# A change to a kernel

A Trainium2 kernel in raw Bass. Each change is traced through the code before it is run; then its result is given, and at the end why.

## The inputs

From the reference program:

~~~python
kernel_name = 'mk_early_fusion_d1_tok_img768_r4_8b5317'
~~~

The reference program's inputs, by name, type and shape:

~~~text
x: float32 [32, 3, 224, 224]
txt: float32 [32, 128, 192]
L0_tok_pl_w: float32 [192, 3, 16, 16]
L0_tok_pl_b: float32 [192]
L0_tok_pl_dw: float32 [192, 1, 3, 3]
L0_tok_pl_pw: float32 [192, 192, 1, 1]
L0_tok_pl_pwb: float32 [192]
L0_tok_pg_w1: float32 [192, 768, 1, 1]
L0_tok_pg_b1: float32 [192]
L0_tok_pg_dw: float32 [192, 1, 3, 3]
L0_tok_pg_pw: float32 [192, 192, 1, 1]
L0_tok_pg_pwb: float32 [192]
L0_tok_pg_w2: float32 [192, 192, 1, 1]
L0_tok_pg_b2: float32 [192]
L0_tok_alpha: float32 [1, 192, 1, 1]
L0_tok_f1_dw: float32 [192, 1, 3, 3]
L0_tok_f1_pw: float32 [192, 192, 1, 1]
L0_tok_f1_pwb: float32 [192]
L0_tok_f2_dw: float32 [192, 1, 3, 3]
L0_tok_f2_pw: float32 [192, 192, 1, 1]
L0_tok_f2_pwb: float32 [192]
L0_tok_f3_dw: float32 [192, 1, 3, 3]
L0_tok_f3_pw: float32 [192, 192, 1, 1]
L0_tok_f3_pwb: float32 [192]
L0_tok_ln_g: float32 [192]
L0_tok_ln_b: float32 [192]
L0_tok_cls: float32 [1, 1, 192]
L0_attn_qw1: float32 [192, 192]
L0_attn_qb1: float32 [192]
L0_attn_qw2: float32 [192, 192]
L0_attn_qb2: float32 [192]
L0_attn_kw1: float32 [192, 192]
L0_attn_kb1: float32 [192]
L0_attn_kw2: float32 [192, 192]
L0_attn_kb2: float32 [192]
L0_attn_vw1: float32 [192, 192]
L0_attn_vb1: float32 [192]
L0_attn_vw2: float32 [192, 192]
L0_attn_vb2: float32 [192]
L0_attn_ln_w: float32 [192]
L0_attn_ln_b: float32 [192]
L0_ffn_w_in: float32 [1024, 192]
L0_ffn_g_in: float32 [192]
L0_ffn_w_out: float32 [192, 512]
L0_ffn_g_out: float32 [512]
~~~

## The kernel

This version passes the check below. Parts that the changes do not touch are left out, as marked.

~~~python
import concourse.bass as bass
from concourse import mybir
from contextlib import ExitStack
F32 = mybir.dt.float32
BF16 = mybir.dt.bfloat16
F16 = mybir.dt.float16
ALU = mybir.AluOpType
ACT = mybir.ActivationFunctionType
AXX = mybir.AxisListType.X
P = 128
D = 192
DB = D - P
IMAGES, SIDE, PATCH, CHANNELS = 32, 14, 16, 3
PAIRS = IMAGES // 2
N_PATCH = SIDE * SIDE
N_TXT = 128
T = 1 + N_PATCH + N_TXT
TILES = 3
ROWS = [P, P, T - 2 * P]
K_EMBED = CHANNELS * PATCH * PATCH
KC = K_EMBED // P
# ... lines 22 to 27 stand in the diff
MAGIC_H = MAGIC + 0x6600
TAPS = 9
B_SUMS = 5
# ... lines 31 to 36 left out
ACC_B = 1 + N_PATCH
VECTORS = ["pl_b", "pl_pwb", "pg_b1", "pg_pwb", "pg_b2", "alpha", "f1_pwb", "f2_pwb",
           "qb1", "kb1", "vb1", "qb2", "kb2"]
# ... lines 40 to 50 stand in the diff
E_LAYERS, H_LAYERS = 2, 3
PW_G, PW_W2, PW_L = range(3)
# ... lines 53 to 65 stand in the diff
        def sb(name, shape, dt=F32):
            return ctx.enter_context(nc.sbuf_tensor(name, shape, dt))
        def sem(name):
            return ctx.enter_context(nc.semaphore(name))
        w_sq = sb("w_sq", [P, len(SQUARES), 6, P])
        w_f3 = sb("w_f3", [P, 3, D])
        w_v2 = sb("w_v2", [P, 3, D])
# ... lines 73 to 76 left out
        c_col = sb("c_col", [P, COLS])
        c_row = sb("c_row", [P, len(BROADS), D])
        c_gout = sb("c_gout", [P, HID])
        c_mask = sb("c_mask", [P, SEAM + 6])
        c_id = sb("c_id", [P, P])
# ... lines 82 to 88 left out
        c_ones = sb("c_ones", [P, P])
# ... lines 90 to 102 left out
        rs_tok, nm_tok = sb("rs_tok", [P, 4]), sb("nm_tok", [P, 4])
        h_sb = sb("h_sb", [P, NT, D])
        hb_sb = sb("hb_sb", [P, NT, D])
# ... lines 106 to 114 stand in the diff
        y_sb = sb("y_sb", [P, NT, D])
        st_a = sb("st_a", [P, NT, 6])
        mv_a = sb("mv_a", [P, NT, 2])
# ... lines 118 to 126 left out
        r1 = sb("r1", [P, NT, 2 * P])
# ... lines 128 to 130 left out
        y_f = sb("y_f", [P, HID])
        sq_f = sb("sq_f", [P, HID])
        yg = sb("yg", [P, HID])
        r2 = sb("r2", [P, HID])
# ... lines 135 to 138 left out
        bank = [ctx.enter_context(nc.psum_tensor(f"bank{i}", [P, 512], F32)) for i in range(8)]
        pAcc, pA, pB, pE = bank[0], bank[1], bank[2], bank[3]
        pT = [bank[4], bank[5]]
# ... lines 142 to 144 left out
        s_early = sem("s_early")
        s_cst = sem("s_cst")
        s_zero = sem("s_zero")
        s_gate = sem("s_gate")
        s_abs = sem("s_abs")
        s_abs2 = sem("s_abs2")
        s_wq = sem("s_wq")
        s_fold = sem("s_fold")
        s_foldev = sem("s_foldev")
        x_loaded = sem("x_loaded")
        emb_full, emb_out = sem("emb_full"), sem("emb_out")
        e_tap, h_tap = sem("e_tap"), sem("h_tap")
        e_mul, h_mul = sem("e_mul"), sem("h_mul")
        e_sum, h_sum = sem("e_sum"), sem("h_sum")
        e_pw, h_pw = sem("e_pw"), sem("h_pw")
        g_act, glob_saved, loc_saved, f1_act = sem("g_act"), sem("glob_saved"), sem("loc_saved"), sem("f1_act")
        h_mixed, r_added = sem("h_mixed"), sem("r_added")
        z_step = sem("z_step")
        z_aff = sem("z_aff")
        tok_h, cls_put, txt_loaded = sem("tok_h"), sem("cls_put"), sem("txt_loaded")
        ln1 = sem("ln1")
        hb_done = sem("hb_done")
        stats_seen = sem("stats_seen")
# ... lines 168 to 173 stand in the diff
        f1s = sem("f1s")
        f_tr1, f_xq, f_in, f_th, f_y = sem("f_tr1"), sem("f_xq"), sem("f_in"), sem("f_th"), sem("f_y")
        f_ss, f_yg, f_s2, f_tr2, f_yq = sem("f_ss"), sem("f_yg"), sem("f_s2"), sem("f_tr2"), sem("f_yq")
        f_o, f_out = sem("f_o"), sem("f_out")
        rs_z, rs_1, rs_o, rs_f, rr_f, rr_h = (sem(x) for x in ("rs_z", "rs_1", "rs_o", "rs_f", "rr_f", "rr_h"))
        f_e = sem("f_e")
        r1_ready, r2_ready = sem("r1_ready"), sem("r2_ready")
        stored = [sem("stored0"), sem("stored1")]
        def colA(name):
            i = 2 * VECTORS.index(name)
            return c_col[:, i:i + 1]
        def colB(name, lo=0, hi=P):
            i = 2 * VECTORS.index(name) + 1
            return c_col[lo:hi, i:i + 1]
# ... lines 188 to 209 left out
        def tok_cols(t):
            return slice(t * P, t * P + ROWS[t])
# ... lines 212 to 221 left out
                return e_sum, (pair * E_LAYERS + layer) * B_SUMS
            return h_sum, (pair * H_LAYERS + layer - F1_) * B_SUMS
        HALF = (slice(0, DB), slice(DB, P))
# ... lines 225 to 239 stand in the diff
                turn(it, it % 2, [0 <= it - k < PAIRS for k in range(DEPTH)])
        block = ctx.enter_context(nc.Block())
        @block.sync
        def _(sp):
            def load_x(pair):
                if not first(pair):
                    sp.wait_ge(emb_full, pair * EMBS)
                sp.dma_start(x_sb[:].rearrange("p k n -> p (k n)"), xt[pair]).then_inc(x_loaded, 16)
            def store(f, n):
                img, t = n // TILES, n % TILES
                sp.wait_ge(f_out, f * NT + n + 1)
                sp.dma_start(out[f * 2 + img, tok_cols(t), :],
                             o_sb[n % 2][0:ROWS[t], :]).then_inc(stored[n % 2], 16)
            def load_txt(b):
# ... lines 254 to 256 left out
                for img in range(2):
                    sp.dma_start(h_sb[ROWS[2]:P, img * TILES + 1, :],
                                 txt[b * 2 + img, 0:P - ROWS[2], :]).then_inc(txt_loaded, 16)
                    sp.dma_start(h_sb[0:ROWS[2], img * TILES + 2, :],
                                 txt[b * 2 + img, P - ROWS[2]:N_TXT, :]).then_inc(txt_loaded, 16)
            def load_cls(b):
                sp.wait_ge(tok_h, (b + 1) * 2)
                for img in range(2):
                    sp.dma_start(h_sb[0:1, img * TILES, :], cls).then_inc(cls_put, 16)
# ... lines 266 to 280 left out
            for dst, src in EARLY:
                sp.dma_start(dst, src).then_inc(s_early, 16)
            load_x(0)
            for dst, src in CONSTS:
                sp.dma_start(dst, src).then_inc(s_cst, 16)
            sp.wait_ge(s_zero, N_ZERO)
# ... lines 287 to 290 left out
        def _(pe):
            mm = nc.tensor.matmul
            def square(i, chunks, dstA, dstB, n, after):
# ... lines 294 to 300 left out
                mm(dstB, w[:, BB, :], chunks[2], start=False, stop=True).then_inc(after, 1)
# ... lines 302 to 317 left out
            def took(a, u):
                if u < U_V2:
                    pe.wait_ge(at_act, a * ACT_UNITS + u + 1)
                elif u < U_SC:
                    pe.wait_ge(v_ready, a * TILES + u - U_V2 + 1)
                elif u < U_Y:
                    pe.wait_ge(sc_masked, a * 2 + u - U_SC + 1)
                else:
                    pe.wait_ge(at_act, a * ACT_UNITS + u - (UNITS - ACT_UNITS) + 1)
            def unit_free(a, u):
                if u >= 2:
                    took(a, u - 2)
                elif not first(a):
                    took(a - 1, UNITS + u - 2)
            def mlp_wide(a, name, u0, src):
                w = w_sq[:, SQUARES.index(name)]
                dst = [pT[(u0 + c) % 2][:, 0:T] for c in range(2)]
                for c in range(2):
# ... lines 336 to 341 stand in the diff
            def mlp_half(a, name, u0, src):
                w = w_sq[:, SQUARES.index(name)]
                dst = pT[(u0 + 2) % 2][:, 0:T]
                unit_free(a, u0 + 2)
                for c in range(2):
                    mm(dst[HALF[c]], w[:, AB0 + c, HALF[c]], src[:, c, :], start=True, stop=False)
                mm(dst, w[:, BB, :], src[:, 2, :], start=False, stop=True).then_inc(at_full, 1)
            def transposes(a, t):
                unit_free(a, U_XT + t)
                pe.wait_ge(x_normed, a * TILES + t + 1)
                n = ROWS[t]
                for j, c in enumerate((0, 2, 1)):
                    done = nc.tensor.transpose(pT[(U_XT + t) % 2][:, c * P:c * P + n],
                                               xh[0:n, t, j * P:(j + 1) * P], c_id[0:n, 0:n])
                done.then_inc(at_full, 1)
            def values(a, t):
                unit_free(a, U_V2 + t)
                if t == 0:
                    took(a, U_V1 + 2)
                n = ROWS[t]
                for img in range(2):
                    dst = pT[(U_V2 + t) % 2][0:n, img * D:(img + 1) * D]
# ... lines 364 to 381 stand in the diff
                    pe.wait_ge(sc_masked, (a + 1) * 2)
                n2 = ROWS[2]
                u, parts = Y_UNITS[i]
                unit_free(a, u)
                for j, (img, t) in enumerate(parts):
                    dst = pT[u % 2][0:ROWS[t], j * D:(j + 1) * D]
                    if t == 0:
                        done = mm(dst, sc0[:, img, 0:P], v_sb[:, 0, img, :], start=True, stop=True)
                    elif t == 1:
                        mm(dst, sc1[:, img, 0:P], v_sb[:, 1, img, :], start=True, stop=False)
                        done = mm(dst, sc0[:, img, P:2 * P], v_sb[:, 0, img, :], start=False, stop=True)
                    else:
                        mm(dst, sc2[0:n2, img, :], v_sb[0:n2, 2, img, :], start=True, stop=False)
                        done = mm(dst, sc1[:, img, P:P + n2], v_sb[:, 1, img, :], start=False, stop=True)
                done.then_inc(at_full, 1)
            def rounded_token_transposes(f, n):
                m = ROWS[n % TILES]
                if n == 0 and first(f):
                    pe.wait_ge(s_wq, WQ_STEPS)
# ... lines 401 to 443 left out
            def layer_G(a):
                if first(a):
                    pe.wait_ge(s_cst, ALL_CONSTS)
# ... lines 447 to 459 left out
            def layer_F1(b):
# ... lines 461 to 463 left out
                pointwise(SQUARES.index("f1_pw"), *acc_chunks(F1_), h_pw)
            def layer_F2(b):
# ... lines 466 to 468 left out
                pointwise(SQUARES.index("f2_pw"), *acc_chunks(F2_), h_pw)
            def layer_F3(b, img):
# ... lines 471 to 474 left out
                for t, m in ((0, P), (1, ROWS[2])):
                    lo = t * P
                    dst = (pA, pB)[img][0:m, t * D:(t + 1) * D]
# ... lines 478 to 483 stand in the diff
                mm(pGT[:, 0:3], c_ones[:, :], c_ws[:, 0:3], start=True, stop=True).then_inc(s_abs2, 1)
# ... lines 485 to 504 stand in the diff
                if on[6]:
                    rounded_hidden_transposes(it - 6, 5)
# ... lines 507 to 513 stand in the diff
                    values(it - 4, 0)
                if on[5]:
                    rounded_token_transposes(it - 5, 1)
                if on[4]:
                    values(it - 4, 1)
                if on[5]:
# ... lines 520 to 527 stand in the diff
                    embed_chunk(it - 1, EMB_LA, range(0, 2))
                if on[5]:
                    ffn_out(it - 5, 0)
                if on[4]:
# ... lines 532 to 557 left out
                    embed_chunk(it, EMB_BB, range(0, 2))
                if on[5]:
                    ffn_in(it - 5, 3)
# ... lines 561 to 566 stand in the diff
                    embed_chunk(it, EMB_BB, range(2, 4))
                if on[3]:
                    mlp_wide(it - 3, "qw1", U_Q1, xT)
# ... lines 570 to 575 left out
                if on[3]:
                    mlp_half(it - 3, "qw1", U_Q1, xT)
# ... lines 578 to 607 left out
            for c in range(CHANNELS):
                for half in range(2):
                    dst = bank[n % 2]
# ... lines 611 to 620 left out
        def _(act):
            go = nc.scalar.activation
            def embed_out(pair, m):
                act.wait_ge(emb_full, pair * EMBS + m + 1)
                if m == EMB_BB:
                    if not first(pair):
                        act.wait_ge(e_mul, pair * E_LAYERS * 2)
                    for img in range(2):
                        o = slice(img * DB, (img + 1) * DB)
                        go(inner_B(padB[0], o.start, o.stop), grid(img_cols(pE, img)[DB:P]), ACT.Gelu,
                           bias=colB("pg_b1", DB, P))
                        done = go(inner_B(padB[1], o.start, o.stop), grid(img_cols(pE, img)[0:DB]), ACT.Gelu,
                                  bias=colB("pl_b", 0, DB))
                else:
# ... lines 635 to 637 left out
                    for img in range(2):
                        done = go(inner_A(padA[layer], img), grid(img_cols(pE, img)), ACT.Gelu, bias=colA(name))
                done.then_inc(emb_out, 1)
            def took(a, u):
                act.wait_ge(at_full, a * UNITS + u + 1)
            def mlp_out(a, u0, dst, name, func, c):
# ... lines 644 to 662 stand in the diff
                    act.wait_ge(h2_ready, a)
                u, parts = Y_UNITS[i]
                took(a, u)
                n = ROWS[parts[0][1]]
                src = pT[u % 2][0:n, 0:2 * D].rearrange("p (j d) -> p j d", j=2)
                lo, hi = (img * TILES + t for img, t in parts)
                go(y_sb[0:n, lo:hi + 1:hi - lo, :], src, ACT.Copy).then_inc(at_act, 1)
# ... lines 670 to 690 left out
            def input_norm(a, t):
                if t == 0:
                    act.wait_ge(rs_1, a * 2 + 2)
                    if not first(a):
                        act.wait_ge(at_full, (a - 1) * UNITS + U_XT + 3)
                m = ROWS[t]
                for n, at, lo, hi in ((t, 0, 0, D), (TILES + t, 2 * P, 0, P), (TILES + t, D, P, D)):
                    done = go(xh[0:m, t, at:at + hi - lo], h_sb[0:m, n, lo:hi], ACT.Identity,
                              bias=nm_a[0:m, n:n + 1], scale=rs_a[0:m, n:n + 1])
                done.then_inc(x_normed, 1)
            def output_norm(a, img):
                act.wait_ge(rs_o, a * 2 + 2)
                for n in range(img * TILES, (img + 1) * TILES):
                    m = ROWS[n % TILES]
                    done = go(y_sb[0:m, n, :], y_sb[0:m, n, :], ACT.Identity,
                              bias=nm_y[0:m, n:n + 1], scale=rs_y[0:m, n:n + 1])
                done.then_inc(y_normed, 1)
            def token_norm(it):
                act.wait_ge(rs_z, it * 2 + 2)
                for img, t, m in CELLS:
                    c = t * 2 + img
                    done = go(z_tok[0:m, t, img, :], z_tok[0:m, t, img, :], ACT.Identity,
                              bias=nm_tok[0:m, c:c + 1], scale=rs_tok[0:m, c:c + 1])
                done.then_inc(z_normed, 1)
            def round_tokens(f, par, n):
                if n == 0:
                    act.wait_ge(f1s, (f + 1) * F1_STEPS)
# ... lines 718 to 720 left out
                go(r1[0:m, n, 0:D], w_g[0:m, n, :], ACT.Copy, scale=sm[par][0:m, 8, n:n + 1],
                   bias=MAGIC_H).then_inc(r1_ready, 1)
            def round_hidden(f, n):
                m = ROWS[n % TILES]
                act.wait_ge(f_s2, (f * NT + n + 1) * S2_STEPS)
                go(r2[0:m, :], yg[0:m, :], ACT.Copy, scale=s2[0:m, 6:7], bias=MAGIC_H).then_inc(r2_ready, 1)
            def rounded_hidden(f, n):
# ... lines 728 to 731 left out
                src = pUP16[:, 0:4 * P].rearrange("p (c n) -> p c n", c=4)
                go(yq[:, :, 0:m], src[:, :, 0:m], ACT.Copy, bias=-HALF_BIAS).then_inc(f_yq, 1)
            def rounded_tokens(f, n):
                m = ROWS[n % TILES]
                act.wait_ge(f_tr1, f * NT + n + 1)
                src = pGT16[:, 0:2 * P].rearrange("p (c n) -> p c n", c=2)
                go(xq[:, :, 0:m], src[:, :, 0:m], ACT.Copy, bias=-HALF_BIAS).then_inc(f_xq, 1)
            def gate_tanh(f, n, par):
                m = ROWS[n % TILES]
                act.wait_ge(f_in, f * NT + n + 1)
                go(th[0:m, :], pGT[0:m, :], ACT.Tanh, scale=sm[par][0:m, 9, n:n + 1]).then_inc(f_th, 1)
            def mean_square(f, n, par):
                m = ROWS[n % TILES]
                act.wait_ge(f_y, (f * NT + n + 1) * 2)
                go(sq_f[0:m, :], y_f[0:m, :], ACT.Square, accum_out=s2[0:m, 0:1]).then_inc(f_ss, 1)
                act.wait_ge(f_ss, f * NT + n + 1)
                go(s2[0:m, 1:2], s2[0:m, 0:1], ACT.Copy, scale=sm[par][0:m, 11, n:n + 1], bias=RMS_EPS).then_inc(f_e, 1)
            def weight_sums():
                act.wait_ge(s_cst, ALL_CONSTS)
# ... lines 751 to 754 left out
            def glob_out(it):
# ... lines 756 to 759 left out
                go(g2B[:, :], pB[:, 0:N_PATCH], ACT.Gelu, bias=colB("pg_pwb")).then_inc(g_act, 1)
            def mix_out(it):
                if first(it):
                    act.wait_ge(s_gate, GATE_STEPS)
# ... lines 764 to 769 left out
            def loc_out(it):
# ... lines 771 to 774 left out
                go(locB[:, :], pB[:, 0:N_PATCH], ACT.Identity, bias=c_gate[:, 9:10]).then_inc(loc_saved, 1)
            def f1_out(it):
# ... lines 777 to 781 left out
                go(inner_B(padB[2]), grid(pB[:, 0:N_PATCH]), ACT.Relu, bias=colB("f1_pwb")).then_inc(f1_act, 1)
            def turn(it, par, on):
# ... lines 784 to 878 left out
                if on[3]:
                    mlp_out(it - 3, U_V1, hv, "vb1", ACT.Gelu, 1)
# ... lines 881 to 884 left out
                if on[3]:
                    mlp_out(it - 3, U_V1, hv, "vb1", ACT.Gelu, 2)
# ... lines 887 to 889 left out
                    mean_square(it - 5, 5, odd)
                    rounded_hidden(it - 5, 4)
                if on[4]:
# ... lines 893 to 911 stand in the diff
                if on[5]:
                    round_hidden(it - 5, 5)
# ... lines 914 to 920 stand in the diff
                    products(it - 1, F1_, range(2, 3))
                if on[4]:
                    round_tokens(it - 4, par, 2)
                    round_tokens(it - 4, par, 3)
# ... lines 925 to 931 stand in the diff
                    rounded_hidden(it - 5, 5)
                if on[4]:
# ... lines 934 to 940 stand in the diff
                    round_tokens(it - 4, par, 5)
                    rounded_tokens(it - 4, 1)
                if on[2]:
# ... lines 944 to 991 left out
            act.wait_ge(s_zero, N_ZERO)
            i = 2 * VECTORS.index("alpha")
            go(c_gate[:, 0:2], c_col[:, i:i + 2], ACT.Tanh).then_inc(s_gate, 1)
            for n in range(KC):
                act.wait_ge(s_fold, n + 1)
                go(w_emb[:, n, EMB_GA, :], bank[n % 2][:, 0:P], ACT.Copy)
                go(w_emb[:, n, EMB_BB, DB:P], bank[n % 2][:, P:D], ACT.Copy).then_inc(s_foldev, 1)
            all_turns(turn)
        @block.vector
        def _(dve):
            v = nc.vector
            def hidden_round(j, f, n, par):
# ... lines 1004 to 1011 left out
                elif j == 1:
                    dve.wait_ge(rr_h, f * NT + n + 1)
                    v.tensor_scalar(c2, e, sm[par][0:m, 10, n:n + 1], None, ALU.mult).then_inc(f_s2, 1)
                elif j == 2:
                    dve.wait_ge(f_s2, base + 2)
                    v.tensor_scalar(mm_, mx, c2, Q_EPS, ALU.mult, ALU.max).then_inc(f_s2, 1)
                elif j == 3:
                    dve.wait_ge(f_s2, base + 3)
                    v.reciprocal(inv, mm_).then_inc(f_s2, 1)
                    v.tensor_scalar(dq2[n % 2][0:m, :], mm_, c_ws[0:m, 9:10], None, ALU.mult).then_inc(f_s2, 1)
                else:
                    dve.wait_ge(f_s2, base + 4)
                    v.tensor_scalar(qs, inv, 127.0, c2, ALU.mult, ALU.mult).then_inc(f_s2, 1)
            def taps(pair, s, *ks):
# ... lines 1026 to 1028 left out
                for k in ks:
                    if k == 0:
# ... lines 1031 to 1049 left out
                        v.tensor_scalar(grid(run), tap_view(pad, ROWS_A, k), tapcol(s, 0, k), None,
                                        ALU.mult).then_inc(tap, 1)
                    else:
# ... lines 1053 to 1059 left out
                        v.scalar_tensor_tensor(grid(acc if k == TAPS - 1 else run), tap_view(pad, ROWS_A, k),
                                               tapcol(s, 0, k), grid(run), ALU.mult, ALU.add).then_inc(tap, 1)
            def mix(it):
# ... lines 1063 to 1069 left out
                v.scalar_tensor_tensor(inner_B(padB[2]), grid(pB[:, 0:N_PATCH]), c_gate[:, 5:6], grid(mixB[:, :]),
                                       ALU.mult, ALU.add).then_inc(h_mixed, 1)
            def add_loc(it):
# ... lines 1073 to 1076 left out
                v.scalar_tensor_tensor(inner_B(padB[2]), grid(pB[:, 0:N_PATCH]), c_gate[:, 11:12], grid(locB[:, :]),
                                       ALU.max, ALU.add).then_inc(r_added, 1)
# ... lines 1079 to 1087 left out
            def token_stats(it):
# ... lines 1089 to 1099 left out
                v.tensor_scalar(rs_tok[:, :], mv_tok[:, :, 1], LN_EPS, None, ALU.add).then_inc(z_step, 1)
# ... lines 1101 to 1110 left out
            def input_stats(a):
# ... lines 1112 to 1119 left out
                v.tensor_scalar(rs_a[:, :], mv_a[:, :, 1], LN_EPS, None, ALU.add).then_inc(ln1, 1)
            def output_bn(a, i):
                u, parts = Y_UNITS[i]
                dve.wait_ge(at_act, a * ACT_UNITS + u - (UNITS - ACT_UNITS) + 1)
# ... lines 1124 to 1128 left out
            def output_stats(a):
# ... lines 1130 to 1137 left out
                v.tensor_scalar(rs_y[:, :], mv_y[:, :, 1], LN_EPS, None, ALU.add).then_inc(a6, 1)
# ... lines 1139 to 1146 left out
            def token_scale_0(f, par):
# ... lines 1148 to 1156 left out
                v.tensor_scalar(rs, mv_f[:, :, 1], LN_EPS, None, ALU.add).then_inc(f1s, 1)
            def token_gain(f, par, tiles):
                if tiles[0] == 0:
                    dve.wait_ge(f1s, f * F1_STEPS + 3)
# ... lines 1161 to 1173 left out
            def token_scale_2(f, par):
# ... lines 1175 to 1177 left out
                v.tensor_tensor(t1, mv_f[:, :, 1], rs, ALU.mult).then_inc(f1s, 1)
                dve.wait_ge(f1s, base + 6)
                v.tensor_tensor(ms, t1, rs, ALU.mult).then_inc(f1s, 1)
                dve.wait_ge(f1s, base + 7)
                v.tensor_scalar(rr, ms, RMS_EPS, None, ALU.add).then_inc(f1s, 1)
            def token_scale_3(f, par):
# ... lines 1184 to 1197 left out
                v.scalar_tensor_tensor(qs, inv, 127.0, c1, ALU.mult, ALU.mult).then_inc(f1s, 1)
            def gated(f, n):
                m = ROWS[n % TILES]
                dve.wait_ge(f_th, f * NT + n + 1)
                v.scalar_tensor_tensor(ya[0:m, :], th[0:m, :], 1.0, pGT[0:m, :], ALU.add,
                                       ALU.mult).then_inc(f_y, 1)
            def finished(f, n, par):
# ... lines 1205 to 1208 left out
                v.scalar_tensor_tensor(o_sb[n % 2][0:m, :], pF[0:m, :], dq2[n % 2][0:m, :],
                                       h2[par][0:m, n, :], ALU.mult, ALU.add).then_inc(f_out, 1)
            def lifted(f, n):
# ... lines 1212 to 1216 left out
                v.tensor_tensor(y_f[0:m, :], ya[0:m, :], pUP[0:m, :], ALU.mult).then_inc(f_y, 1)
            def values_out(a, t):
                dve.wait_ge(at_full, a * UNITS + U_V2 + t + 1)
                m = ROWS[t]
# ... lines 1221 to 1233 stand in the diff
                def wdone(ins):
                    steps[0] += 1
                    ins.then_inc(s_wq, 1)
                    dve.wait_ge(s_wq, steps[0])
                wdone(v.tensor_copy(c_ws[:, 0:3], pGT[:, 0:3]))
                wdone(v.tensor_copy(c_id16[:, :], c_id[:, :]))
                wdone(v.tensor_tensor(c_ws[:, 3:4], c_ws[:, 0:1], c_ws[:, 1:2], ALU.add))
                wdone(v.tensor_scalar(c_ws[:, 4:5], c_ws[:, 3:4], 1.0 / (2 * HID * D), Q_EPS, ALU.mult, ALU.max))
                wdone(v.tensor_scalar(c_ws[:, 5:6], c_ws[:, 2:3], 1.0 / (HID * D), Q_EPS, ALU.mult, ALU.max))
                wdone(v.reciprocal(c_ws[:, 6:8], c_ws[:, 4:6]))
                wdone(v.tensor_scalar(c_ws[:, 8:9], c_ws[:, 4:5], 1.0 / 254.0, None, ALU.mult))
                wdone(v.tensor_scalar(c_ws[:, 9:10], c_ws[:, 5:6], 1.0 / 127.0, None, ALU.mult))
                for w32, w16, sc in ((w_in32, w_in, 6), (w_out32, w_out, 7)):
                    wdone(v.tensor_scalar(w32[:], w32[:], c_ws[:, sc:sc + 1], MAGIC, ALU.mult, ALU.add))
# ... lines 1248 to 1250 left out
            def turn(it, par, on):
# ... lines 1252 to 1328 left out
                    token_gain(it - 4, par, range(3, 6))
                if on[5]:
                    hidden_round(0, it - 5, 4, odd)
# ... lines 1332 to 1337 stand in the diff
                    token_scale_1(it - 4, par)
                if on[5]:
                    hidden_round(2, it - 5, 4, odd)
# ... lines 1341 to 1421 left out
                if on[0]:
                    taps(it, G_, 0)
                if on[4]:
# ... lines 1425 to 1430 stand in the diff
                    taps(it, G_, 1)
                if on[4]:
                    hidden_round(0, it - 4, 1, par)
# ... lines 1434 to 1469 left out
            dve.wait_ge(s_zero, N_ZERO)
# ... lines 1471 to 1487 left out
        def _(pool):
# ... lines 1489 to 1492 left out
            def hidden_scale(f, n):
# ... lines 1494 to 1497 left out
                g.tensor_tensor(yg[0:m, :], y_f[0:m, :], c_gout[0:m, :], ALU.mult).then_inc(f_yg, 1)
# ... lines 1499 to 1501 left out
            def sum_products(pair, s, j):
# ... lines 1503 to 1505 left out
                if j == 0:
                    pool.wait_ge(muls, made + 1)
                    g.tensor_tensor(pr[:, 0:2, :], pr[:, 0:2, :], pr[:, 2:4, :], ALU.add).then_inc(added, 1)
                elif j == 1:
                    pool.wait_ge(muls, made + 2)
                    g.tensor_tensor(pr[:, 4:6, :], pr[:, 4:6, :], pr[:, 6:8, :], ALU.add).then_inc(added, 1)
                elif j == 2:
                    pool.wait_ge(added, base + 2)
                    g.tensor_tensor(pr[:, 0:2, :], pr[:, 0:2, :], pr[:, 4:6, :], ALU.add).then_inc(added, 1)
                elif j == 3:
                    pool.wait_ge(added, base + 3)
                    g.tensor_tensor(pr[:, 0, :], pr[:, 0, :], pr[:, 1, :], ALU.add).then_inc(added, 1)
                else:
# ... lines 1519 to 1525 left out
                    g.tensor_tensor(accB[ACC[s]][:, 1:1 + N_PATCH], pr[:, 0, :], pr[:, TAPS - 1, :],
                                    ALU.add).then_inc(added, 1)
            def center(rs, nm, at, after):
                root(rs[:, :]).then_inc(after, 1)
                pool.wait_ge(after, at)
                g.tensor_tensor(nm[:, :], nm[:, :], rs[:, :], ALU.mult).then_inc(after, 1)
# ... lines 1532 to 1537 left out
            def output_gain(f):
                pool.wait_ge(y_normed, (f + 1) * 2)
                g.tensor_tensor(y_sb[:, :, :], y_sb[:, :, :], wide(row("attn_ln_w"), NT),
                                ALU.mult).then_inc(y_scaled, 1)
            def output_add(f, par):
# ... lines 1543 to 1545 left out
                g.tensor_tensor(h2[par][:, :, :], y_sb[:, :, :], hb_sb[:, :, :],
                                ALU.add).then_inc(h2_ready, 1)
            def biased_tokens(c):
# ... lines 1549 to 1553 left out
                g.tensor_tensor(hb_sb[:, :, :], h_sb[:, :, :], wide(row("attn_ln_b"), NT),
                                ALU.add).then_inc(hb_done, 1)
# ... lines 1556 to 1558 left out
            def first_root(f, par):
                pool.wait_ge(f1s, f * F1_STEPS + 3)
                root(sm[par][:, 0, :]).then_inc(rs_f, 1)
            def second_root(f, par):
                pool.wait_ge(f1s, f * F1_STEPS + 8)
                root(sm[par][:, 3, :]).then_inc(rr_f, 1)
            def token_gain(b, t):
                if first(b):
                    pool.wait_ge(s_cst, ALL_CONSTS)
                pool.wait_ge(z_normed, b + 1)
                m = (P, ROWS[2])[t]
                g.tensor_tensor(z_tok[0:m, t, :, :], z_tok[0:m, t, :, :], wide(row("ln_g", m), 2),
                                ALU.mult).then_inc(z_aff, 1)
            def token_add(b, t):
# ... lines 1573 to 1577 left out
                g.tensor_tensor(h_sb[0:m, t:t + TILES + 1:TILES, :], z_tok[0:m, t, :, :],
                                wide(row("ln_b", m), 2), ALU.add).then_inc(tok_h, 1)
# ... lines 1580 to 1661 left out
            for ap, value in FILL:
                g.memset(ap, value).then_inc(s_zero, 1)
            all_turns(turn)
def kernel(**inputs):
# ... lines 1666 to 1669 left out
    tok = {k[len("L0_tok_"):]: val for k, val in a.items() if k.startswith("L0_tok_")}
    att = {k[len("L0_attn_"):]: val for k, val in a.items() if k.startswith("L0_attn_")}
# ... lines 1672 to 1674 left out
    def pair_blocks(w):
        o = np.zeros((P, 6, P), np.float32)
        o[:, AA] = w[:P, :P]
        o[:DB, B0A] = w[P:, :P]
        o[DB:, B1A] = w[P:, :P]
        o[:, AB0, :DB] = w[:P, P:]
        o[:, AB1, DB:] = w[:P, P:]
        o[:DB, BB, :DB] = w[P:, P:]
        o[DB:, BB, DB:] = w[P:, P:]
        return o
    def token_blocks(w):
        o = np.zeros((P, 3, D), np.float32)
        o[:, 0] = w[:P]
        o[:DB, 1] = w[P:]
        o[DB:, 2] = w[P:]
        return o
# ... lines 1691 to 1698 stand in the diff
    haar = np.ones((PATCH * PATCH, PATCH, PATCH), np.float32)
    for level in range(4):
        digit = (np.arange(PATCH * PATCH) >> (2 * (3 - level))) & 3
        bit = (np.arange(PATCH) >> level) & 1
        cols_ = 1 - 2 * ((digit >> 1)[:, None] & bit[None])
        rows_ = 1 - 2 * ((digit & 1)[:, None] & bit[None])
        haar *= 0.5 * rows_[:, :, None] * cols_[:, None, :]
    haar = chunks(haar.reshape(PATCH * PATCH, PATCH * PATCH).astype(np.float32))
    vec = {**tok, **att}
    cols = np.zeros((P, COLS), np.float32)
    def put(i, j, val):
        cols[:, i:i + val.shape[1]] = val[:P]
        cols[:, j:j + val.shape[1]] = np.concatenate([val[P:], val[P:]])
    for n, name in enumerate(VECTORS):
        put(2 * n, 2 * n + 1, vec[name].reshape(D, 1))
    for n, name in enumerate(DWS):
        i = 2 * len(VECTORS) + 2 * TAPS * n
        put(i, i + TAPS, tok[name].reshape(D, TAPS))
    brow = {"f3_pwb": tok["f3_pwb"], "ln_g": tok["ln_g"], "ln_b": tok["ln_b"], "vb2": att["vb2"],
            "attn_ln_w": att["ln_w"], "attn_ln_b": att["ln_b"], "g_in": ffn["g_in"]}
    broads = np.ascontiguousarray(np.broadcast_to(np.stack([brow[k] for k in BROADS])[None], (P, len(BROADS), D)))
    gout = np.ascontiguousarray(np.broadcast_to(ffn["g_out"][None], (P, HID)))
    win = np.zeros((P, 2, 2 * HID), np.float32)
    win[:, 0] = ffn["w_in"].T[:P]
# ... lines 1723 to 1729 stand in the diff
            "ident": np.eye(P, dtype=np.float32)}
    nc = bacc.Bacc("TRN2", target_bir_lowering=False, num_devices=1)
    arrays, args = {}, {}
    for name, val in host.items():
        arrays[name] = np.ascontiguousarray(val)
        args[name] = nc.dram_tensor(name, arrays[name].shape, F32, kind="ExternalInput").ap()
    args["out"] = nc.dram_tensor("out", (IMAGES, T, D), F32, kind="ExternalOutput").ap()
    build(nc, **args)
    r = run_bass_kernel_spmd(nc, [arrays], core_ids=[0])
    return r.results[0]["out"]
~~~

## The check

Each version is built for the chip and then run in the instruction-level simulator with its race detector on. The run must end, and the outputs must be finite and agree with the reference within bounds. A version can fail by a data race, a semaphore race, a deadlock, NaN or inf, wrong values, a read of memory that it has not written, or a refusal by the build. The simulator fills memory that was never written with NaN and refuses most reads of bytes that still belong to an earlier tile.

## Change 1, to the kernel above

~~~diff
--- before.py
+++ after.py
@@ -22,6 +22,7 @@
 HID = 512
 SPAN = 64
 SEAM = P + SPAN - 1
+R_AT = SEAM + P + ROWS[2] + ROWS[2]
 LN_EPS, RMS_EPS, Q_EPS = 1e-5, 1e-6, 1e-5
 MAGIC = 12582912.0
 HALF_BIAS = 1536.0
@@ -40,11 +41,11 @@
 DWS = ["pg_dw", "pl_dw", "f1_dw", "f2_dw", "f3_dw"]
 COLS = 2 * len(VECTORS) + 2 * TAPS * len(DWS)
 BROADS = ["f3_pwb", "ln_g", "ln_b", "vb2", "attn_ln_w", "attn_ln_b", "g_in"]
-SQUARES = ["pl_pw", "pg_pw", "pg_w2", "f1_pw", "f2_pw", "qw1", "kw1", "vw1", "qw2", "kw2"]
+SQUARES = ["pl_pw", "pg_pw", "pg_w2", "f1_pw", "f2_pw", "qw1", "kw1", "vw1", "qk2"]
 AA, B0A, B1A, AB0, AB1, BB = range(6)
-U_XT, U_Q1, U_K1, U_V1, U_Q2, U_K2, U_V2, U_SC, U_Y = 0, 3, 6, 9, 12, 15, 18, 21, 23
-UNITS = 26
-ACT_UNITS = 21
+U_XT, U_Q1, U_K1, U_V1, U_K2, U_V2, U_SC, U_Y = 0, 3, 6, 9, 12, 15, 18, 20
+UNITS = 23
+ACT_UNITS = 18
 EMB_BB, EMB_GA, EMB_LA = range(3)
 EMBS = 3
 G_, L_, F1_, F2_, F3_ = range(5)
@@ -53,13 +54,13 @@
 PW_F1, PW_F2, PW_F3 = range(3)
 PWS = 3
 NT = 2 * TILES
-F1_STEPS, S2_STEPS, WQ_STEPS, GATE_STEPS = 16, 6, 14, 8
+F1_STEPS, S2_STEPS, WQ_STEPS, GATE_STEPS, QK_STEPS = 16, 6, 14, 8, 2
 DEPTH = 7
 def first(pair):
     return pair == 0
 def last(pair):
     return pair == PAIRS - 1
-def build(nc, xt, txt, cls, squares, f3w, v2w, plw, w1w, haar, cols, broads, gout, win, wout, mask,
+def build(nc, xt, txt, cls, squares, qk2t, f3w, v2w, plw, w1w, haar, cols, broads, gout, win, wout, mask,
           ident, out):
     ctx = ExitStack()
     with ctx:
@@ -106,9 +107,10 @@
         xh = sb("xh", [P, TILES, 3 * P])
         xT = sb("xT", [P, 3, T])
         hq, hk, hv = sb("hq", [P, 3, T]), sb("hk", [P, 3, T]), sb("hv", [P, 3, T])
-        q2 = sb("q2", [P, 4, T])
         k2 = sb("k2", [P, 3, T])
         v_sb = sb("v_sb", [P, TILES, 2, D])
+        c_qk = sb("c_qk", [P, 9])
+        r_key = sb("r_key", [P, TILES, 2])
         sc0 = sb("sc0", [P, 2, 2 * P])
         sc1 = sb("sc1", [P, 2, P + ROWS[2]])
         sc2 = sb("sc2", [P, 2, ROWS[2]])
@@ -168,6 +170,8 @@
         x_normed, y_normed, z_normed = sem("x_normed"), sem("y_normed"), sem("z_normed")
         at_full = sem("at_full")
         at_act = sem("at_act")
+        s_qk, s_qkw = sem("s_qk"), sem("s_qkw")
+        r_full, r_saved = sem("r_full"), sem("r_saved")
         v_ready, sc_masked = sem("v_ready"), sem("sc_masked")
         a6 = sem("a6")
         y_scaled, h2_ready = sem("y_scaled"), sem("h2_ready")
@@ -225,15 +229,18 @@
         ACC = {G_: 1, L_: 1, F1_: 0, F2_: 0, F3_: 0}
         EARLY = [(t_haar, haar), (w_glob, w1w), (c_col[:], cols),
                  (w_emb[:, :, EMB_LA, :], plw[:, :, 0:P]), (w_emb[:, :, EMB_BB, 0:DB], plw[:, :, P:D])]
+        t_q2 = y_f[:, :].rearrange("p (k n) -> p k n", k=2)
+        t_k2 = r2[:, :].rearrange("p (k n) -> p k n", k=2)
         CONSTS = [(w_sq[:], squares), (w_in32[:], win), (w_out32[:], wout), (c_row[:], broads),
-                  (w_f3[:], f3w), (w_v2[:], v2w), (c_gout[:], gout), (c_mask[:], mask), (c_id[:], ident)]
+                  (w_f3[:], f3w), (w_v2[:], v2w), (c_gout[:], gout), (c_mask[:], mask), (c_id[:], ident),
+                  (t_q2[:], qk2t[0]), (t_k2[:], qk2t[1])]
         ALL_EARLY, ALL_CONSTS = 16 * len(EARLY), 16 * len(CONSTS)
         Y_UNITS = ((U_Y, ((0, 0), (0, 1))), (U_Y + 1, ((0, 2), (1, 2))), (U_Y + 2, ((1, 0), (1, 1))))
         CELLS = [(img, t, (P, ROWS[2])[t]) for img in range(2) for t in range(2)]
         FILL = [(t[:], 0.0) for t in (*padA, *padB, h_sb, y_sb, v_sb, sc2, mv_tok, mv_a, mv_y, mv_f, w_g)]
         FILL += [(t[:, 0:1], 0.0) for t in (*accA, *accB)]
         FILL += [(c_mhalf[:], -0.5)]
-        FILL += [(q2[:, 2:4, :], 0.0), (sc0[:, :, SEAM:2 * P], 0.0), (r1[:, :, D:2 * P], MAGIC_H), (c_ones[:], 1.0)]
+        FILL += [(c_qk[:, 0:2], 0.0), (sc0[:, :, SEAM:2 * P], 0.0), (r1[:, :, D:2 * P], MAGIC_H), (c_ones[:], 1.0)]
         N_ZERO = len(FILL)
         def all_turns(turn):
             for it in range(PAIRS + DEPTH - 1):
@@ -336,6 +343,8 @@
                     unit_free(a, u0 + c)
                     if u0 == U_Q1 and c == 0:
                         took(a, U_XT + 2)
+                    if u0 == U_K2 and c == 0 and first(a):
+                        pe.wait_ge(s_qkw, QK_STEPS)
                     mm(dst[c], w[:, AA, :], src[:, c, :], start=True, stop=False)
                 for c in range(2):
                     mm(dst[c], w[HALF[c], B0A + c, :], src[HALF[c], 2, :], start=False, stop=True).then_inc(at_full, 1)
@@ -364,18 +373,27 @@
                     mm(dst, hv[:, img, tok_cols(t)], w_v2[:, 0, :], start=True, stop=False)
                     done = mm(dst, hv[:, 2, tok_cols(t)], w_v2[:, 1 + img, :], start=False, stop=True)
                 done.then_inc(at_full, 1)
-            def scores(a, img):
-                if img == 0:
-                    took(a, U_K2 + 2)
-                unit_free(a, U_SC + img)
+            def scores(a):
+                took(a, U_K2 + 2)
+                unit_free(a, U_SC)
+                for t in range(TILES):
+                    r = pT[U_SC % 2][0:ROWS[t], R_AT + 2 * t:R_AT + 2 * t + 2]
+                    mm(r, hk[:, 2, tok_cols(t)], c_qk[:, 0:2], start=True, stop=False)
+                    for img in range(2):
+                        done = mm(r[:, img:img + 1], hk[:, img, tok_cols(t)], c_qk[:, 2:3], start=False, stop=img == 1)
+                done.then_inc(r_full, 1)
+                unit_free(a, U_SC + 1)
                 at = 0
                 for t, n in ((0, SEAM), (1, P + ROWS[2]), (2, ROWS[2])):
-                    dst = pT[(U_SC + img) % 2][0:ROWS[t], at:at + n]
+                    dst = [pT[(U_SC + img) % 2][0:ROWS[t], at:at + n] for img in range(2)]
                     q = slice(t * P, t * P + n)
-                    mm(dst, k2[:, img, tok_cols(t)], q2[:, img, q], start=True, stop=False)
-                    done = mm(dst, k2[:, 2, tok_cols(t)], q2[:, 2 + img, q], start=False, stop=True)
+                    for img in range(2):
+                        mm(dst[img], k2[:, img, tok_cols(t)], hq[:, img, q], start=True, stop=False)
+                    for img in range(2):
+                        done = mm(dst[img], k2[HALF[img], 2, tok_cols(t)], hq[HALF[img], 2, q], start=False, stop=True)
+                        if t == 2:
+                            done.then_inc(at_full, 1)
                     at += n
-                done.then_inc(at_full, 1)
             def mixed_values(a, i):
                 if i == 0:
                     pe.wait_ge(v_ready, (a + 1) * TILES)
@@ -478,6 +496,22 @@
                     mm(dst, accA[0][:, img * IMG1 + lo:img * IMG1 + lo + m], w_f3[:, 0, :], start=True, stop=False)
                     done = mm(dst, accB[0][:, lo:lo + m], w_f3[:, 1 + img, :], start=False, stop=True)
                 done.then_inc(h_pw, 1)
+            def query_key_weights():
+                pe.wait_ge(s_cst, ALL_CONSTS)
+                pe.wait_ge(s_qkw, 1)
+                cut = (slice(0, P), slice(0, DB))
+                for half in range(2):
+                    for o in range(2):
+                        mm(pT[0][:, half * D:(half + 1) * D], t_k2[cut[o], o, half * P:(half + 1) * P],
+                           t_q2[cut[o], o, 0:D], start=o == 0, stop=o == 1)
+                for j, (w, b) in enumerate(((t_k2, "qb2"), (t_k2, "qb2"), (t_q2, "kb2"), (t_q2, "kb2"))):
+                    half = j % 2
+                    for o in range(2):
+                        mm(pT[1][:, j:j + 1], w[cut[o], o, half * P:(half + 1) * P],
+                           colA(b) if o == 0 else colB(b, 0, DB), start=o == 0, stop=o == 1)
+                for o in range(2):
+                    done = mm(pT[1][:, 4:5], c_ones[cut[o], :], c_qk[cut[o], 7 + o:8 + o], start=o == 0, stop=o == 1)
+                done.then_inc(s_qk, 1)
             def weight_totals():
                 pe.wait_ge(s_zero, N_ZERO)
                 pe.wait_ge(s_abs, 3)
@@ -485,20 +519,16 @@
             def turn(it, par, on):
                 if on[6]:
                     rounded_hidden_transposes(it - 6, 4)
-                if on[4]:
-                    mlp_wide(it - 4, "qw2", U_Q2, hq)
                 if on[6]:
                     ffn_out(it - 6, 4)
                 if on[1]:
                     embed_chunk(it - 1, EMB_GA, range(2, 4))
                 if on[5]:
                     rounded_token_transposes(it - 5, 0)
-                if on[4]:
-                    mlp_half(it - 4, "qw2", U_Q2, hq)
                 if on[5]:
                     ffn_in(it - 5, 0)
                 if on[4]:
-                    mlp_wide(it - 4, "kw2", U_K2, hk)
+                    mlp_wide(it - 4, "qk2", U_K2, hk)
                 if on[3]:
                     layer_F3(it - 3, 0)
                     layer_F3(it - 3, 1)
@@ -507,7 +537,7 @@
                 if on[1]:
                     embed_chunk(it - 1, EMB_GA, range(4, 6))
                 if on[4]:
-                    mlp_half(it - 4, "kw2", U_K2, hk)
+                    mlp_half(it - 4, "qk2", U_K2, hk)
                 if on[6]:
                     ffn_out(it - 6, 5)
                 if on[4]:
@@ -520,8 +550,7 @@
                     ffn_in(it - 5, 1)
                 if on[4]:
                     values(it - 4, 2)
-                    scores(it - 4, 0)
-                    scores(it - 4, 1)
+                    scores(it - 4)
                 if on[5]:
                     rounded_hidden_transposes(it - 5, 0)
                 if on[1]:
@@ -561,6 +590,7 @@
                 if on[1]:
                     if first(it - 1):
                         weight_totals()
+                        query_key_weights()
                 if on[3]:
                     transposes(it - 3, 2)
                 if on[0]:
@@ -644,19 +674,14 @@
                 took(a, u0 + c)
                 go(dst[:, c, :], pT[(u0 + c) % 2][:, 0:T], func,
                    bias=colA(name) if c < 2 else colB(name)).then_inc(at_act, 1)
+            def keys_out(a, c):
+                took(a, U_K2 + c)
+                go(k2[:, c, :], pT[(U_K2 + c) % 2][:, 0:T], ACT.Identity,
+                   bias=c_qk[:, 4:5] if c < 2 else c_qk[:, 5:6]).then_inc(at_act, 1)
             def transposed(a, t):
                 took(a, U_XT + t)
                 src = pT[(U_XT + t) % 2][:, 0:3 * P].rearrange("p (c n) -> p c n", c=3)
                 go(xT[:, :, tok_cols(t)], src[:, :, 0:ROWS[t]], ACT.Copy).then_inc(at_act, 1)
-            def queries_out(a, c):
-                took(a, U_Q2 + c)
-                src = pT[(U_Q2 + c) % 2]
-                if c < 2:
-                    done = go(q2[:, c, :], src[:, 0:T], ACT.Identity, bias=colA("qb2"))
-                else:
-                    go(q2[0:DB, 2, :], src[0:DB, 0:T], ACT.Identity, bias=colB("qb2", 0, DB))
-                    done = go(q2[DB:P, 3, :], src[DB:P, 0:T], ACT.Identity, bias=colB("qb2", DB, P))
-                done.then_inc(at_act, 1)
             def mixed_values_out(a, i):
                 if i == 0 and not first(a):
                     act.wait_ge(y_scaled, a)
@@ -893,19 +918,13 @@
                     round_tokens(it - 4, par, 0)
                 if on[2]:
                     products(it - 2, F3_, range(6, 7))
-                if on[3]:
-                    queries_out(it - 3, 0)
                 if on[2]:
                     products(it - 2, F3_, range(7, 8))
                     products(it - 2, F3_, range(8, 9))
-                if on[3]:
-                    queries_out(it - 3, 1)
                 if on[4]:
                     rounded_tokens(it - 4, 0)
                 if on[1]:
                     loc_out(it - 1)
-                if on[3]:
-                    queries_out(it - 3, 2)
                 if on[4]:
                     gate_tanh(it - 4, 0, par)
                     round_tokens(it - 4, par, 1)
@@ -914,7 +933,7 @@
                 if on[0]:
                     products(it, G_, range(8, 9))
                 if on[3]:
-                    mlp_out(it - 3, U_K2, k2, "kb2", ACT.Identity, 0)
+                    keys_out(it - 3, 0)
                 if on[1]:
                     products(it - 1, F1_, range(0, 1))
                     products(it - 1, F1_, range(1, 2))
@@ -925,7 +944,7 @@
                 if on[1]:
                     products(it - 1, F1_, range(3, 4))
                 if on[3]:
-                    mlp_out(it - 3, U_K2, k2, "kb2", ACT.Identity, 1)
+                    keys_out(it - 3, 1)
                 if on[1]:
                     products(it - 1, F1_, range(4, 5))
                 if on[5]:
@@ -934,7 +953,7 @@
                     mean_square(it - 4, 0, par)
                     round_tokens(it - 4, par, 4)
                 if on[3]:
-                    mlp_out(it - 3, U_K2, k2, "kb2", ACT.Identity, 2)
+                    keys_out(it - 3, 2)
                 if on[0]:
                     embed_out(it, EMB_GA)
                 if on[4]:
@@ -1221,13 +1240,43 @@
                 src = pT[(U_V2 + t) % 2][0:m, 0:2 * D].rearrange("p (i d) -> p i d", i=2)
                 v.tensor_tensor(v_sb[0:m, t, :, :], src, wide(row("vb2", m), 2), ALU.add).then_inc(v_ready, 1)
             def scores_out(a, img):
+                n1, n2 = P + ROWS[2], ROWS[2]
+                if img == 0:
+                    dve.wait_ge(r_saved, a + 1)
                 dve.wait_ge(at_full, a * UNITS + U_SC + img + 1)
-                n1, n2 = P + ROWS[2], ROWS[2]
                 src = pT[(U_SC + img) % 2]
-                v.tensor_tensor(sc0[:, img, 0:SEAM], src[:, 0:SEAM], c_mask[:, 0:SEAM], ALU.mult)
-                v.tensor_tensor(sc1[:, img, :], src[:, SEAM:SEAM + n1], c_mask[:, 0:n1], ALU.mult)
-                v.tensor_tensor(sc2[0:n2, img, :], src[0:n2, SEAM + n1:SEAM + n1 + n2], c_mask[0:n2, 0:n2],
-                                ALU.mult).then_inc(sc_masked, 1)
+                v.scalar_tensor_tensor(sc0[:, img, 0:SEAM], src[:, 0:SEAM], r_key[:, 0, img:img + 1], c_mask[:, 0:SEAM],
+                                       ALU.add, ALU.mult)
+                v.scalar_tensor_tensor(sc1[:, img, :], src[:, SEAM:SEAM + n1], r_key[:, 1, img:img + 1], c_mask[:, 0:n1],
+                                       ALU.add, ALU.mult)
+                v.scalar_tensor_tensor(sc2[0:n2, img, :], src[0:n2, SEAM + n1:SEAM + n1 + n2], r_key[0:n2, 2, img:img + 1],
+                                       c_mask[0:n2, 0:n2], ALU.add, ALU.mult).then_inc(sc_masked, 1)
+            def key_offsets(a):
+                dve.wait_ge(r_full, a + 1)
+                if not first(a):
+                    dve.wait_ge(sc_masked, a * 2)
+                n2 = ROWS[2]
+                src = pT[U_SC % 2][:, R_AT:R_AT + 6].rearrange("p (t i) -> p t i", i=2)
+                v.tensor_scalar(r_key[:, 0:2, :], src[:, 0:2, :], c_qk[:, 6:7], None, ALU.add)
+                v.tensor_scalar(r_key[0:n2, 2, :], src[0:n2, 2, :], c_qk[0:n2, 6:7], None, ALU.add).then_inc(r_saved, 1)
+            def query_key_blocks():
+                dve.wait_ge(s_cst, ALL_CONSTS)
+                dve.wait_ge(s_zero, N_ZERO)
+                qb, kb = (2 * VECTORS.index(x) for x in ("qb2", "kb2"))
+                v.tensor_tensor(c_qk[:, 7:9], c_col[:, qb:qb + 2], c_col[:, kb:kb + 2], ALU.mult).then_inc(s_qkw, 1)
+                dve.wait_ge(s_qk, 1)
+                w, top, low = w_sq[:, SQUARES.index("qk2")], HALF[0], HALF[1]
+                v.tensor_copy(w[:, AA, :], pT[0][:, 0:P])
+                v.tensor_copy(w[top, B0A, :], pT[0][top, D:D + P])
+                v.tensor_copy(w[low, B1A, :], pT[0][low, D:D + P])
+                v.tensor_copy(w[:, AB0, 0:DB], pT[0][:, P:D])
+                v.tensor_copy(w[:, AB1, DB:P], pT[0][:, P:D])
+                v.tensor_copy(w[top, BB, 0:DB], pT[0][top, D + P:2 * D])
+                v.tensor_copy(w[low, BB, DB:P], pT[0][low, D + P:2 * D])
+                v.tensor_copy(c_qk[top, 0:1], pT[1][top, 1:2])
+                v.tensor_copy(c_qk[low, 1:2], pT[1][low, 1:2])
+                v.tensor_copy(c_qk[:, 2:4], pT[1][:, 0:2])
+                v.tensor_copy(c_qk[:, 4:7], pT[1][:, 2:5]).then_inc(s_qkw, 1)
             def ternary_weights():
                 dve.wait_ge(s_abs2, 1)
                 steps = [0]
@@ -1332,6 +1381,7 @@
                 if on[1]:
                     if first(it - 1):
                         ternary_weights()
+                        query_key_blocks()
                 if on[5]:
                     hidden_round(1, it - 5, 4, odd)
                 if on[4]:
@@ -1425,6 +1475,7 @@
                     gated(it - 4, 1)
                     lifted(it - 4, 1)
                 if on[3]:
+                    key_offsets(it - 3)
                     scores_out(it - 3, 0)
                     scores_out(it - 3, 1)
                 if on[0]:
@@ -1691,8 +1742,15 @@
     x = a["x"].reshape(PAIRS, 2, CHANNELS, SIDE, PATCH, SIDE, PATCH).transpose(0, 2, 4, 6, 1, 3, 5)
     x = x.reshape(PAIRS, KC, P, 2 * N_PATCH).transpose(0, 2, 1, 3).reshape(PAIRS, P, KC * 2 * N_PATCH)
     sq = {**{k: tok[k][:, :, 0, 0].T for k in ("pl_pw", "pg_pw", "pg_w2", "f1_pw", "f2_pw")},
-          **{k: att[k] for k in ("qw1", "kw1", "vw1", "qw2", "kw2")}}
+          **{k: att[k] for k in ("qw1", "kw1", "vw1")}, "qk2": np.zeros((D, D), np.float32)}
     squares = np.stack([pair_blocks(sq[k]) for k in SQUARES], 1)
+    def output_rows(w):
+        o = np.zeros((P, 2, 2 * P), np.float32)
+        t = np.concatenate([w.T, w.T[:, P:]], 1)
+        o[:, 0] = t[:P]
+        o[:DB, 1] = t[P:]
+        return o
+    qk2t = np.stack([output_rows(att["qw2"]), output_rows(att["kw2"])])
     plw = chunks(tok["pl_w"].reshape(D, K_EMBED).T)
     w1 = tok["pg_w1"].reshape(D, PATCH * PATCH, CHANNELS).transpose(1, 2, 0)
     w1w = chunks(w1)
@@ -1723,7 +1781,7 @@
     win[:DB, 1] = ffn["w_in"].T[P:]
     key, query = np.arange(P)[:, None], np.arange(SEAM + 6)[None]
     mask = ((query - key >= 0) & (query - key < SPAN)) / np.float32(np.sqrt(D * SPAN))
-    host = {"xt": x, "txt": a["txt"], "cls": tok["cls"].reshape(1, D), "squares": squares,
+    host = {"xt": x, "txt": a["txt"], "cls": tok["cls"].reshape(1, D), "squares": squares, "qk2t": qk2t,
             "f3w": token_blocks(tok["f3_pw"][:, :, 0, 0].T), "v2w": token_blocks(att["vw2"]), "plw": plw, "w1w": w1w,
             "haar": haar, "cols": cols, "broads": broads, "gout": gout, "win": win,
             "wout": chunks(np.ascontiguousarray(ffn["w_out"].T)), "mask": mask.astype(np.float32),
~~~

### Trace

1. The hunks, in order.
- `R_AT = SEAM + P + ROWS[2] + ROWS[2]`: T = 325, ROWS[2] = 69, SEAM = 191, so R_AT = 457.
- `SQUARES` loses qw2 and kw2 and gains qk2. The units become U_K2 12, U_V2 15, U_SC 18, U_Y 20, UNITS 23, ACT_UNITS 18.
- `QK_STEPS` = 2, new input `qk2t`.
- `q2` goes; `c_qk` [P,9] and `r_key` [P,3,2] come.
- New semaphores `s_qk`, `s_qkw`, `r_full`, `r_saved`.
- `t_q2`, `t_k2` alias `y_f`, `r2` and join CONSTS; FILL zeroes `c_qk[:, 0:2]`.
- `mlp_wide` waits for `s_qkw` before qk2.
- `scores(a)` writes `r` into pT[0] columns 457 to 462, then scores into pT[0] and pT[1] from `k2` and `hq`.
- `query_key_weights` on TensorE writes pT[0] and pT[1].
- TensorE turn: qw2 calls removed, new calls placed.
- ScalarE: `keys_out` added, `queries_out` removed.
- VectorE: `scores_out` adds `r_key`; `key_offsets` and `query_key_blocks` added.
- Host: zero blocks for qk2, and `output_rows`.

2. Unit counts. `at_full` per pair: 3 transposes, 9 for q1, k1, v1, 3 for qk2, 3 values, 2 scores, 3 mixed, total 23. `at_act`: 15 units below U_V2 plus 3 Y units, total 18; unit 20 waits `20 - 5 + 1 = 16`, the first Y copy. For a = 15 the last wait is 15*18 + 18 = 288, the final count. Three units were removed, so parities flip: K2 uses pT[0,1,0], V2 uses pT[1,0,1], scores pT[0], pT[1], Y pT[0,1,0]. With UNITS odd, unit 22 and the next unit 0 both use pT[0], while `unit_free(a, 0)` waits only `took(a-1, 21)`. Does a transpose into pT[0] overtake the ScalarE copy of unit 22? `transposes` also runs `pe.wait_ge(x_normed, a * TILES + t + 1)`, and `x_normed` comes from ScalarE. Whether `input_norm(a, 0)` follows `mixed_values_out(a-1, 2)` lies in lines left out. Unit 1 in pT[1] waits `took(a-1, 22)`, which covers unit 21. The point stays open.

3. Removed waits. `mlp_wide("qw2")` and `mlp_half("qw2")` carried `unit_free(a, 12)` to `unit_free(a, 14)`; qk2 now carries the same numbers, `took(a,10)`, `took(a,11)`, `took(a,12)`, and they cover the previous readers of each bank. `hk` (units 6 to 8) and `hq` (units 3 to 5) precede these counts on `at_act`. The next pair's write of `hq` waits on `at_full` of a later unit, and the Trainium skill, page TensorE: Matmul & The Clock Gate, states that matmuls start and end in program order, so the reads in `scores` are over.

4. Start-up fold. `query_key_blocks` waits `s_cst`, `s_zero`, writes `c_qk[:, 7:9]`, raises `s_qkw` to 1. TensorE waits `s_qkw >= 1`, raises `s_qk`, VectorE copies and raises `s_qkw` to 2. Both calls stand at it = 1, after `weight_totals` and `ternary_weights`, in the same order on both engines, so no cycle forms. The first attention unit runs at it = 3. Its transposes into pT[0] need an order after the VectorE copies; that runs through `x_normed`, `rs_1` and `ln1` from `input_stats` later on VectorE, partly left out. `y_f` and `r2` are first rewritten at it = 4 or later, behind `s_qk` through VectorE. Whether `y_f` or `r2` already serve as start-up aliases is in lines left out.

5. Fold values. `t[o, j]` = w[j, o], with columns 192 to 255 repeating inputs 128 to 191. Half 0 gives M[0:128, 0:192] with M = Wk Wq^T, half 1 gives M[128:192] on both partition halves. The seven copies match `pair_blocks`, and the zero parts come from the host. pT[1] columns 0, 1 hold Wk·qb2, columns 2, 3 hold Wq·kb2, column 4 the scalar qb2·kb2. `c_qk[:, 4:6]` biases `k2`, `c_qk[:, 0:3]` feeds `r`, `c_qk[:, 6]` is the constant. The groups in one bank close one after another, so a later `start=True` leaves finished data alone. The algebra reproduces k·q.

6. The `r` groups. For each t, `start=True` writes two columns, then two matmuls add one column each. Columns 457 to 462 fit in 512 and lie past the scores, which end at 191 + 197 + 69 = 457. The score matmuls later clear bits, not data. For t = 2 only 69 rows are written, and `key_offsets` reads `src[0:n2, 2, :]` alone there. `r_key` is guarded by `sc_masked >= a*2` and `r_saved`. No unwritten read arises.

7. Bank pT[0] between `r_full` and `r_saved`. TensorE runs `done.then_inc(r_full, 1)`, then `unit_free(a, U_SC + 1)`, which is `took(a, 17)`, that is `v_ready >= a*3 + 3`, then `mm(dst[0], k2[:, 0, ...], hq[:, 0, q], start=True)` into pT[0] columns 0 to 190 on all 128 partitions. VectorE runs `dve.wait_ge(r_full, a + 1)`, then reads `pT[U_SC % 2][:, R_AT:R_AT + 6]`, also pT[0], all partitions. Does anything hold the score matmuls until that read ends? `r_saved` is waited on only in `scores_out`, by VectorE itself. `v_ready` = a*3 + 3 comes from `values_out(a, 2)`, which must stand before `scores_out` on VectorE, since that function waits for the scores; `key_offsets` is placed directly before `scores_out`, so `values_out(a, 2)` precedes it too and says nothing about its read. In the other direction `key_offsets` does not wait `at_full >= a*23 + 19`. For a = 0: `r_full` reaches 1, `v_ready` reaches 3, and both engines are free at once, TensorE with six matmuls into pT[0], VectorE with two reads of it. The Trainium skill, page PSUM — Partial Sum Buffer, states that two engines on one bank and quadrant collide even on disjoint columns, and that guards go by bank, not by address. The pair is unordered for every a from 0 to 15.

8. Remaining places. The two closing score matmuls use `k2[HALF[img]]`, different row tiles, but write different banks. At t = 2, `at_full` rises to 19 after pT[0]'s last write and to 20 after pT[1]'s, and `scores_out` waits for each. In `query_key_weights` the `cut` matmuls both start at partition 0. New VectorE operands take one PSUM input, and SBUF inputs start at partition 0; the `low` copies have one input. SBUF shrinks overall, with one square and `q2` gone.

9. Weighing. The values and counts hold, and no wait cycle shows. The reuse of pT[0] from unit 22 to unit 0 in step 2 is possible but undecided, and would come later. The conflict of step 7 follows from printed lines, holds on every schedule as a missing order, and is met at the first pair. The doubt is whether the detector flags disjoint columns of a bank. The forecast is a PSUM bank conflict on pT[0] between `key_offsets` and the score matmuls.

Verdict before the run: it fails with a data race (chance of passing: 22 in 100).

### Result

The version failed with a data race.

~~~text
PsumBankConflict: PSUM bank conflict (core 0): DVE READ(bank4) and the earlier PE WRITE(bank4) both use PSUM bank 4, partitions 0-31, and nothing orders them: the earlier instruction is PE instruction #267 and engine DVE is only synchronized with PE instructions through #258.
Prior Instruction I-793 :  PE Matmult out=[dt.float32@bank4_set+388:[[512, 69], [1, 69]]] in=[dt.float32@hq_set+256:[[975, 128], [1, 69]], dt.float32@k2_set+256:[[975, 128], [1, 69]]] start_tensor_calc=True stop_tensor_calc=False tile_size=(128, 128) tile_position=(0, 0) 
Current Instruction I-9930 : DVE TensorScalarPtr wait:S[r_full]>=1 out=[dt.float32@r_key_set:[[6, 128], [1, 4]]] in=[dt.float32@bank4_set+457:[[512, 128], [1, 4]], dt.float32@c_qk_set+6:[[9, 128], [1, 1]]] op0=AluOpType.add reverse0=False op1=AluOpType.bypass reverse1=False apply_transpose=False is_tensor_scalar_addr=False is_scalar_tensor_tensor=False is_tensor_tensor_scan=False negate_second_output=False 
~~~

## Trying a fix

Step 7 found it: `bank4` is pT[0], PE #267 a score matmul, and `r_full` orders DVE only through #258. `key_offsets` should wait for pT[0]'s closing `at_full`; this adds no PE wait. Step 2's odd-`UNITS` gap needs unit 0 to await unit 22.

~~~diff
--- before.py
+++ after.py
@@ -172,5 +172,5 @@
         at_act = sem("at_act")
         s_qk, s_qkw = sem("s_qk"), sem("s_qkw")
-        r_full, r_saved = sem("r_full"), sem("r_saved")
+        r_saved = sem("r_saved")
         v_ready, sc_masked = sem("v_ready"), sem("sc_masked")
         a6 = sem("a6")
@@ -336,5 +336,5 @@
                     took(a, u - 2)
                 elif not first(a):
-                    took(a - 1, UNITS + u - 2)
+                    took(a - 1, UNITS - 1)
             def mlp_wide(a, name, u0, src):
                 w = w_sq[:, SQUARES.index(name)]
@@ -382,5 +382,4 @@
                     for img in range(2):
                         done = mm(r[:, img:img + 1], hk[:, img, tok_cols(t)], c_qk[:, 2:3], start=False, stop=img == 1)
-                done.then_inc(r_full, 1)
                 unit_free(a, U_SC + 1)
                 at = 0
@@ -1253,5 +1252,5 @@
                                        c_mask[0:n2, 0:n2], ALU.add, ALU.mult).then_inc(sc_masked, 1)
             def key_offsets(a):
-                dve.wait_ge(r_full, a + 1)
+                dve.wait_ge(at_full, a * UNITS + U_SC + 1)
                 if not first(a):
                     dve.wait_ge(sc_masked, a * 2)
~~~

Count a*23 + 19 follows the last score write to pT[0], and its next writer, unit 20, waits for `sc_masked`, raised after the offset reads. The later groups leave columns 457 to 462 intact. Unit 0 now waits for unit 22's copy, which could only block if left-out ScalarE work before that copy needs later TensorE work. Faults in start-up aliases or left-out orders may still be hidden. Chance of passing: 80 in 100.

The patched version passed the check.

The run confirms the cure: `key_offsets` now reads pT[0] after its last score write. It gives up the early read beside those matmuls, the overlap that was the fault. The patched version was not run on a chip. "Step 2's odd-`UNITS` gap needs unit 0 to await unit 22" guesses at left-out lines: step 2 left the point open, and no run tested that hunk alone, so its need is not proven.

## Why change 1 failed

The deciding rule is in the message and in the Trainium skill, page PSUM — Partial Sum Buffer, which agree: two engines on one bank and quadrant collide even on disjoint columns. Before the change only `scores_out` read the scores, and it read each bank behind that bank's `at_full` count. By that page a chip would report a collision in the failing version and likely read wrong data wherever the streams overlap (not run).

The trace in hindsight. The forecast was right, by the real cause, and step 7 decided it. The message settles step 9's doubt: the detector flags disjoint columns of one bank. Step 2's open point, pT[0] reused from unit 22 to unit 0, and step 4's points on the start-up copies and the `y_f`, `r2` aliases rested on left-out lines. The patched version makes unit 0 wait for unit 22, so its run does not say whether the older wait was enough. It keeps the start-up lines, and the simulator reported nothing there.

To carry over. When a change packs a second result into spare columns of a PSUM bank that TensorE goes on writing, check that every matmul into that bank and quadrant is ordered against the read: either it ends before the reader's wait is met, as in the patch, or TensorE waits for the read before it issues it. A semaphore that only marks the reader's own columns as finished does not order the matmuls that follow it.
